# A change to a kernel

A Trainium2 kernel in raw Bass for eight cores. Each change is traced through the code before it is run; then its result is given, and at the end why.

## The inputs

From the reference program:

~~~python
kernel_name = 'mk_seq_preln_d1_jaxref_1024_db268a'
def setup_inputs(seed: int = 0):
    np.random.seed(seed)
    _w = jnp.asarray
    def _L0_attn_setup():
        import jax, jax.numpy as jnp
        import numpy as np
        NUM_HEADS = 1
        LN_EPS = 1e-05
        key = jax.random.key(seed)
        ks = jax.random.split(key, 4)
        B, L, D = (8, 4096, 1024)
        x = jax.random.normal(ks[0], (B, L, D), dtype=jnp.float32)
        qkv_w = jax.random.normal(ks[1], (3 * D, D), dtype=jnp.float32) * np.float32(np.sqrt(1.0 / D))
        qkv_b = jnp.zeros((3 * D,), dtype=jnp.float32)
        proj_w = jax.random.normal(ks[2], (D, D), dtype=jnp.float32) * np.float32(np.sqrt(1.0 / D))
        proj_b = jnp.zeros((D,), dtype=jnp.float32)
        return {'x': x, 'norm_w': jnp.ones((D,), dtype=jnp.float32), 'norm_b': jnp.zeros((D,), dtype=jnp.float32), 'qkv_w': qkv_w, 'qkv_b': qkv_b, 'proj_w': proj_w, 'proj_b': proj_b}
    _L0_attn_in = _L0_attn_setup()
    def _L0_ffn_setup():
        import jax, jax.numpy as jnp
        import numpy as np
        MANT_BITS = 8
        _PWL_X = jnp.linspace(-4.0, 4.0, 33, dtype=jnp.float32)
        _PWL_Y = 0.5 * _PWL_X * (1.0 + jax.lax.erf(_PWL_X / jnp.sqrt(jnp.float32(2.0))))
        def float2fix(x, mantissa_bits):
            s = jnp.float32(2.0 ** mantissa_bits)
            q = jnp.round(x * s) / s
            return x + jax.lax.stop_gradient(q - x)
        def pwlin_gelu_basic(x, mantissa_bits_in, mantissa_bits_out):
            xq = float2fix(x, mantissa_bits_in)
            y = jnp.interp(xq, _PWL_X, _PWL_Y)
            y = jnp.where(xq > 4.0, xq, jnp.where(xq < -4.0, jnp.float32(0.0), y))
            return float2fix(y, mantissa_bits_out)
        key = jax.random.key(seed)
        k_x, k_w1, k_b1, k_w2, k_b2 = jax.random.split(key, 5)
        dim, ff_dim = (1024, 4096)
        B, S = (32, 512)
        sc1 = 1.0 / np.sqrt(dim)
        sc2 = 1.0 / np.sqrt(ff_dim)
        return {'x': jax.random.normal(k_x, (B, S, dim), dtype=jnp.float32), 'w1': jax.random.uniform(k_w1, (dim, ff_dim), jnp.float32, -sc1, sc1), 'b1': jax.random.uniform(k_b1, (ff_dim,), jnp.float32, -sc1, sc1), 'w2': jax.random.uniform(k_w2, (ff_dim, dim), jnp.float32, -sc2, sc2), 'b2': jax.random.uniform(k_b2, (dim,), jnp.float32, -sc2, sc2)}
    _L0_ffn_in = _L0_ffn_setup()
    _d = {
        "L0_attn_x": _L0_attn_in["x"],
        "L0_attn_norm_w": _L0_attn_in["norm_w"],
        "L0_attn_norm_b": _L0_attn_in["norm_b"],
        "L0_attn_qkv_w": _L0_attn_in["qkv_w"],
        "L0_attn_qkv_b": _L0_attn_in["qkv_b"],
        "L0_attn_proj_w": _L0_attn_in["proj_w"],
        "L0_attn_proj_b": _L0_attn_in["proj_b"],
        "L0_ffn_w1": _L0_ffn_in["w1"],
        "L0_ffn_b1": _L0_ffn_in["b1"],
        "L0_ffn_w2": _L0_ffn_in["w2"],
        "L0_ffn_b2": _L0_ffn_in["b2"],
    }
    _x0 = _d["L0_attn_x"]
    _d["L0_attn_x"] = jax.random.normal(jax.random.fold_in(jax.random.key(seed), 1), (16, 2048, 1024), dtype=_x0.dtype)
    del _x0
    return _d
~~~

## The kernel

This version passes the check below. Parts that the changes do not touch are left out, as marked.

~~~python
import contextlib
import numpy as np
import ml_dtypes
import concourse.bass as bass
import concourse.mybir as mybir
from concourse.bass_utils import run_bass_kernel_spmd
F32 = mybir.dt.float32
BF16 = mybir.dt.bfloat16
I32 = mybir.dt.int32
AF = mybir.ActivationFunctionType
ALU = mybir.AluOpType
AX = mybir.AxisListType
T = 4096
TB = 2048
NB = 16
D = 1024
FF = 4096
NF = 32
LAG = 4
SCALE = float(np.float32(1.0) / np.float32(np.sqrt(np.float32(2048.0))))
EPS = 1e-5
BASE = 1152
CAP = 229344
OFF_Z = BASE
OFF_WQ = OFF_Z + 32768
OFF_WK = OFF_WQ + 16384
OFF_P = OFF_WK + 16384
OFF_GW = OFF_P + 16384
OFF_WV = OFF_GW + 16384
OFF_TM = OFF_WV + 16384
OFF_ZT = OFF_TM + 16384
OFF_N = OFF_ZT + 32768
OFF_EZ = OFF_N + 16384
OFF_RING = OFF_EZ + 4096
OFF_RB = OFF_RING + 6 * 4096
OFF_NW = OFF_RB + 4096
OFF_ROWS = OFF_NW + 4096
OFF_BVR = OFF_ROWS + 4096
OFF_SMALL = OFF_BVR + 2048
DTB = {F32: 4, BF16: 2, I32: 4}
LO = [0, 1, 2, 3]
HI = [4, 5, 6, 7]
XB = [LO, HI]
YB = [HI, LO]
G_GROUPS = [(0, 512, 1024, 0, 0), (1, 640, 1024, 1, 0), (7, 896, 1024, 1, 384), (2, 768, 1024, 2, 0),
            (6, 768, 1024, 2, 256), (3, 896, 1024, 3, 0), (5, 640, 1024, 3, 128), (3, 384, 896, 4, 0),
            (2, 256, 768, 5, 0), (4, 512, 1024, 6, 0), (1, 128, 640, 7, 0), (0, 0, 512, 8, 0)]
G_BANK = [[0, 1, 2, 3, 7, 6, 0, 5, 4], [3, 4, 5, 6, 7, 0, 1, 2, 3]]
TR_PLACE = {7: (1, 0), 6: (2, 0), 5: (3, 0), 4: (0, 0), 3: (0, 512), 2: (3, 640), 1: (2, 768)}
def build_program():
    nc = bass.Bass("TRN2", target_bir_lowering=False, dynamic_dma_scratch_size=1024)
    def din(name, shape, dtype=F32):
        return nc.dram_tensor(name, shape, dtype, kind="ExternalInput").ap()
# ... lines 54 to 69 left out
    ys = nc.dram_tensor("ys", [T, D], F32, kind="ExternalOutput").ap()
    zscr = nc.dram_tensor("zscr", [T, D], BF16, kind="Internal").ap()
    z2scr = nc.dram_tensor("z2scr", [T, D], BF16, kind="Internal").ap()
    x1scr = nc.dram_tensor("x1scr", [T, D], F32, kind="Internal").ap()
    with contextlib.ExitStack() as stack:
        E = stack.enter_context
        def sb(name, shape, dtype, off):
            need = DTB[dtype]
            for s_ in shape[1:]:
                need *= s_
            assert off + need <= CAP, (name, off, need)
            return nc.alloc_sbuf_tensor_at(name, list(shape), dtype, offset=off)
        Z = sb("Z", [128, 16, 1024], BF16, OFF_Z)
# ... lines 83 to 102 left out
        b2b = sb("b2b", [128, 1024], F32, OFF_RB)
# ... lines 104 to 106 left out
        bvr = sb("bvr", [128, 8, 128], BF16, OFF_BVR)
        w1 = sb("w1", [128, 32, 1024], BF16, OFF_Z)
        w2 = sb("w2", [128, 32, 1024], BF16, OFF_P)
        yt = sb("yt", [128, 32, 512], BF16, OFF_ZT)
        z2cm = [sb("z2cmA", [128, 8, 512], BF16, OFF_NW), sb("z2cmB", [128, 8, 512], BF16, OFF_RING)]
        ub = [sb(f"ub{i}", [128, 512], I32, OFF_RING + 8192 + 2048 * i) for i in range(2)]
        xh = [sb(f"xh{i}", [128, 512], F32, OFF_RING + 12288 + 2048 * i) for i in range(6)]
        kb = [sb(f"kb{i}", [128, 512], I32, OFF_N + 10240 * i) for i in range(2)]
        mb_ = [sb(f"mb{i}", [128, 512], F32, OFF_N + 10240 * i) for i in range(2)]
        ab = [sb(f"ab{i}", [128, 512], I32, OFF_N + 10240 * i + 2048) for i in range(2)]
        rb_ = [sb(f"rbits{i}", [128, 512], I32, OFF_N + 10240 * i + 4096) for i in range(2)]
        ga = [sb(f"ga{i}", [128, 512], F32, OFF_N + 10240 * i + 6144) for i in range(2)]
        gb = [sb(f"gb{i}", [128, 512], F32, OFF_N + 10240 * i + 8192) for i in range(2)]
        small_next = [OFF_SMALL]
        def small(name, shape, dtype=F32):
            need = DTB[dtype]
            for s_ in shape[1:]:
                need *= s_
            off = small_next[0]
            small_next[0] = off + (need + 31) // 32 * 32
            return sb(name, shape, dtype, off)
# ... lines 128 to 130 left out
        b1x = small("b1x", [128, 32])
# ... lines 132 to 156 left out
        c025 = small("c025", [128, 1])
        ones = small("ones", [128, 1])
        pf = E(nc.psum_tensor("pf", [128, 4096], F32))
        def bank(i, n=512, off=0):
            return pf[:, 512 * i + off:512 * i + off + n]
        def bank16(i):
            return pf[:, 512 * i:512 * (i + 1)].bitcast(BF16)
        names = ["d_const", "d_nwb", "d_nbb", "d_rows", "d_pb", "d_b2", "d_zst", "d_zt",
                 "pe_g", "pe_tr", "pe_t1", "pe_sum", "pe_mv", "pe_s", "pe_m", "pe_n", "pe_rb", "pe_out",
                 "pe_h", "pe_o",
                 "v_set", "v_bn", "v_st", "v_sr", "v_nms", "v_ap", "v_a12", "v_g", "v_t1", "v_sc", "v_col", "v_rows",
                 "v_max", "v_mb", "v_bv", "v_bvs", "v_bvr", "v_rc", "v_w", "v_m", "v_n", "v_rb",
                 "v_x1", "v_bn2", "v_st2", "v_sr2", "v_nms2", "v_ar", "v_mul", "v_h", "v_u", "v_o",
                 "a_sd", "a_z", "a_wq", "a_sdx", "a_tr", "a_t1", "a_exp", "a_m", "a_n", "a_tl", "a_sd2",
                 "a_z2", "a_k", "a_g", "a_i",
                 "g_acc", "g_wk", "g_p", "g_wv", "g_rb", "g_w1", "g_w2", "g_d", "g_b2"]
        S = {n: E(nc.semaphore(n)) for n in names}
        d_ring = [E(nc.semaphore(f"d_ring{i}")) for i in range(6)]
        d_x1st = [E(nc.semaphore(f"d_x1st{i}")) for i in range(4)]
        d_z2st = [E(nc.semaphore(f"d_z2st{i}")) for i in range(2)]
        d_z2cm = [E(nc.semaphore(f"d_z2cm{i}")) for i in range(2)]
        d_xh = [E(nc.semaphore(f"d_xh{i}")) for i in range(6)]
        d_out = [E(nc.semaphore(f"d_out{i}")) for i in range(6)]
        U_X0, U_WQ, U_WK, U_P, U_WV, U_X1 = 0, 16, 24, 32, 40, 48
        U_O = [64, 128]
        U_W1, U_W2A, U_W2B = 80, 112, 144
        def landed(eng, u):
            eng.wait_ge(d_ring[u % 6], 16 * (u // 6 + 1))
        def sync_program(s):
            def load(u, src):
                s.dma_start(out=ring[u % 6][:], in_=src).then_inc(d_ring[u % 6], 16)
            def store_z(t):
                s.dma_start(out=zscr[128 * t:128 * (t + 1), :], in_=Z[:, t % 16, :]).then_inc(S["d_zst"], 16)
            def load_zt(b):
                for j in range(8):
                    s.dma_start(out=zt[:, j, :], in_=zscr[TB * b:TB * (b + 1), 128 * j:128 * (j + 1)],
                                transpose=True).then_inc(S["d_zt"], 16)
            def load_z2cm(c):
                for j in range(8):
                    s.dma_start(out=z2cm[c % 2][:, j, :],
                                in_=z2scr[512 * c:512 * (c + 1), 128 * j:128 * (j + 1)],
                                transpose=True).then_inc(d_z2cm[c % 2], 16)
            def x_tile(g):
                return xs[128 * g:128 * (g + 1), :]
# ... lines 201 to 291 left out
            s.wait_ge(S["g_rb"], 32)
            s.dma_start(out=b2b[:], in_=b2b_h).then_inc(S["d_b2"], 16)
            for k in range(10):
                s.wait_ge(S["g_w2"], 16 + k + 1)
# ... lines 296 to 299 left out
            for i in range(2):
                s.wait_ge(d_z2st[i], 256)
            def half_tile(ap, c, k):
                r = 128 * (4 * c + k % 4)
                return ap[r:r + 128, 512 * (k // 4):512 * (k // 4 + 1)]
            for c in range(8):
                if c < 7:
                    if c >= 1:
                        s.wait_ge(S["pe_h"], 32 * c)
                    load_z2cm(c + 1)
                for k in range(6):
                    n = 8 * c + k
                    if n >= 6:
                        s.wait_ge(d_out[n % 6], 16 * (n // 6))
                    s.dma_start(out=xh[n % 6][:], in_=half_tile(x1scr, c, k)).then_inc(d_xh[n % 6], 16)
                for k in range(8):
                    n = 8 * c + k
                    s.wait_ge(S["v_o"], n + 1)
                    s.dma_start(out=half_tile(ys, c, k), in_=xh[n % 6][:]).then_inc(d_out[n % 6], 16)
                    if k in (2, 3):
                        n2 = 8 * c + k + 4
                        s.wait_ge(d_out[n2 % 6], 16 * (n2 // 6))
                        s.dma_start(out=xh[n2 % 6][:], in_=half_tile(x1scr, c, k + 4)).then_inc(d_xh[n2 % 6], 16)
            for i in range(6):
                s.wait_ge(d_out[i], 16 * len(range(i, 64, 6)))
        def tensor_program(t):
            def g_mm(b, idx, tile, start, stop):
                row, c0, c1, gb_, off = G_GROUPS[idx]
                first = off == 0
                return t.matmul(bank(G_BANK[b][gb_], c1 - c0, off), Z[:, tile, 128 * row:128 * (row + 1)],
                                Z[:, tile, c0:c1], start=start, stop=stop, skip_group_check=not first)
            def transposes(b, j):
                if j == 7 or b == 1:
                    t.wait_ge(S["d_const"], 48)
                bk, off = TR_PLACE[j]
                out = bank16(bk)
                for i in range(j):
                    mm = t.transpose(out[:, off + 128 * i:off + 128 * (i + 1)], gm[:, i, 128 * j:128 * (j + 1)],
                                     ident[:])
                mm.then_inc(S["pe_tr"], 1)
            def col_sums(b, bk):
                t.wait_ge(S["g_acc"], 15 * (b + 1))
                for j in range(8):
                    mm = t.matmul(bank(bk, 1, j), acc[:, 128 * j:128 * (j + 1)], ones[:], start=True, stop=True)
                mm.then_inc(S["pe_sum"], 1)
            def t1_tile(b, i):
# ... lines 346 to 348 left out
                if i >= 4:
                    q = i - 4
                    t.wait_ge(S["v_t1"] if q % 2 else S["a_t1"], 8 * b + q // 2 + 1)
                for j in range(8):
                    if b == 0 and h == 0 and d == 7:
# ... lines 354 to 388 left out
            def wait_m(b, i):
                t.wait_ge(S["v_m"] if i % 2 else S["a_m"], 8 * b + i // 2 + 1)
# ... lines 391 to 409 left out
            def wait_n_slot(b, s):
                if s in (8, 9):
                    t.wait_ge(S["v_rb"], 2 * b + s - 7)
                else:
                    j = s if s < 8 else s - 2
                    t.wait_ge(S["v_n"] if j % 2 else S["a_n"], 8 * b + j // 2 + 1)
# ... lines 416 to 447 left out
            def out_tile(b, m):
                g = 16 * b + m
                pair = YB[b][2 * (m % 2)]
                if m >= 2:
                    t.wait_ge(S["v_x1"], g - 1)
                for d in range(8):
                    for h in range(2):
                        mm = t.matmul(bank(pair + h), zt[:, d, 128 * m:128 * (m + 1)],
                                      nn[:, d, 512 * h:512 * (h + 1)], start=(d == 0), stop=(d == 7))
                mm.then_inc(S["pe_out"], 1)
            def wait_n_all(b):
                t.wait_ge(S["a_n"], 8 * (b + 1))
                t.wait_ge(S["v_n"], 8 * (b + 1))
                t.wait_ge(S["d_zt"], 128 * (b + 1))
# ... lines 462 to 527 left out
            for i in range(16):
                t1_tile(1, i)
            t.wait_ge(S["v_x1"], 16)
            matvecs(1)
            scores(1)
# ... lines 533 to 536 left out
            for m in range(16):
                out_tile(1, m)
            def w1_col(ft, j):
                o = 512 * (j % 2) + 128 * (ft % 4)
                return slice(o, o + 128)
            def ffn2(c, ft, tt, h, bk):
                return t.matmul(bank(bk), yt[:, ft, 128 * tt:128 * (tt + 1)], w2[:, ft, 512 * h:512 * (h + 1)],
                                start=(ft == 0), stop=(ft == 31))
            def ffn2_first(c, ft):
                t.wait_ge(S["a_i"], 32 * c + ft + 1)
                if c == 0:
                    t.wait_ge(S["g_w2"], ft + 1)
                for tt in range(4):
                    if ft == 0 and c >= 1:
                        t.wait_ge(S["v_u"], 8 * (c - 1) + 4 + tt + 1)
                    elif ft == 0 and tt == 0:
                        t.wait_ge(S["v_x1"], 32)
                    mm = ffn2(c, ft, tt, 0, XB[c % 2][tt])
                    if ft == 31:
                        mm.then_inc(S["pe_o"], 1)
            for c in range(8):
                hb = YB[c % 2]
                if c == 0:
                    t.wait_ge(S["g_w1"], 32)
                t.wait_ge(d_z2cm[c % 2], 128 * (c // 2 + 1))
                for ft in range(32):
                    n = 32 * c + ft
                    if ft >= 4:
                        t.wait_ge(S["a_k"], n - 3)
                    elif c >= 1:
                        t.wait_ge(S["v_u"], 8 * (c - 1) + ft + 1)
                    for j in range(8):
                        mm = t.matmul(bank(hb[ft % 4]), w1[:, 4 * (ft // 4) + j // 2, w1_col(ft, j)],
                                      z2cm[c % 2][:, j, :], start=(j == 0), stop=(j == 7))
                    mm.then_inc(S["pe_h"], 1)
                    if ft >= LAG:
                        ffn2_first(c, ft - LAG)
                t.wait_ge(S["a_k"], 32 * c + 29)
                for ft in range(32 - LAG):
                    ffn2(c, ft, 0, 1, hb[0])
                for ft in range(32 - LAG, 32):
                    ffn2_first(c, ft)
                for ft in range(32 - LAG, 32):
                    mm = ffn2(c, ft, 0, 1, hb[0])
                mm.then_inc(S["pe_o"], 1)
                t.wait_ge(S["a_k"], 32 * c + 32)
                for tt in range(1, 4):
                    for ft in range(32):
                        mm = ffn2(c, ft, tt, 1, hb[tt])
                    mm.then_inc(S["pe_o"], 1)
        def vector_program(v):
            v.memset(ceps[:], EPS)
            v.memset(ceps2[:], EPS * EPS)
            v.memset(c025[:], 0.25)
            v.memset(ones[:], 1.0).then_inc(S["v_set"], 1)
            def stats(g, u):
                landed(v, u)
                if g >= 2:
                    v.wait_ge(S["v_st"], g - 1)
                for h in range(2):
                    v.bn_stats(out=bn[g % 2][:, h, :], in_=ring[u % 6][:, 512 * h:512 * (h + 1)]
                               ).then_inc(S["v_bn"], 1)
                v.wait_ge(S["v_bn"], 2 * g + 2)
                v.bn_aggr(out=mv[:, g, :], in_=bn[g % 2][:]).then_inc(S["v_st"], 1)
            def finish_stats(g):
                v.wait_ge(S["a_sd"], g + 1)
                v.reciprocal(out=sr[:, g:g + 1], in_=sd[:, g:g + 1]).then_inc(S["v_sr"], 1)
                v.wait_ge(S["v_sr"], g + 1)
                v.scalar_tensor_tensor(out=nms[:, g:g + 1], in0=mv[:, g, 0:1], scalar=-1.0, in1=sr[:, g:g + 1],
                                       op0=ALU.mult, op1=ALU.mult).then_inc(S["v_nms"], 1)
            def residual_scales(b):
                o = slice(16 * b, 16 * (b + 1))
                v.wait_ge(S["a_sdx"], b + 1)
                v.reciprocal(out=sx[:, o], in_=sdx[:, o]).then_inc(S["v_ap"], 1)
                v.wait_ge(S["v_ap"], b + 1)
                v.tensor_scalar(out=A1[:, o], in0=sx[:, o], scalar1=1.0, scalar2=None, op0=ALU.add)
                v.scalar_tensor_tensor(out=A2[:, o], in0=mv[:, o, 0], scalar=-1.0, in1=sx[:, o],
                                       op0=ALU.mult, op1=ALU.mult).then_inc(S["v_a12"], 1)
            def gram_evict(b):
                if b == 0:
# ... lines 617 to 627 left out
            def t1_evict(b, i):
                h, d = i // 8, 7 - i % 8
                v.wait_ge(S["pe_t1"], 16 * b + i + 1)
                v.tensor_copy(out=t1m[:, d, 512 * h:512 * (h + 1)],
                              in_=bank(YB[b][3 - i % 4])).then_inc(S["v_t1"], 1)
# ... lines 633 to 675 left out
            def bias_v(j):
                u = U_WV + j
                landed(v, u)
                if j == 0:
                    v.wait_ge(S["d_nbb"], 16)
                v.scalar_tensor_tensor(out=junk[:], in0=ring[u % 6][:], scalar=1.0, in1=nbb[:], op0=ALU.mult,
                                       op1=ALU.mult, accum_out=bvn[:, j:j + 1]).then_inc(S["v_bv"], 1)
            def bias_v_rows():
                v.wait_ge(S["v_bv"], 8)
                v.tensor_tensor(out=bvs[:], in0=bvn[:], in1=bvc, op=ALU.add).then_inc(S["v_bvs"], 1)
                v.wait_ge(S["v_bvs"], 1)
                for j in range(8):
                    v.tensor_scalar(out=bvr[:, j, :], in0=ident[:], scalar1=0.0, scalar2=bvs[:, j:j + 1],
                                    op0=ALU.mult, op1=ALU.add).then_inc(S["v_bvr"], 1)
            def m_evict(b, i):
                v.wait_ge(S["pe_m"], 16 * b + i + 1)
                v.tensor_copy(out=mm_[:, i // 2, 512 * (i % 2):512 * (i % 2 + 1)],
                              in_=bank((XB[b] + YB[b])[i % 8])).then_inc(S["v_m"], 1)
            def n_evict(b, i):
                s = i if i < 8 else i + 2
                v.wait_ge(S["pe_n"], 16 * b + i + 1)
                v.tensor_scalar(out=nn[:, i // 2, 512 * (i % 2):512 * (i % 2 + 1)],
                                in0=bank((XB[b] + YB[b])[s % 8]), scalar1=nwc[:, i // 2:i // 2 + 1],
                                scalar2=None, op0=ALU.mult).then_inc(S["v_n"], 1)
            def rb_evict(b):
                v.wait_ge(S["d_pb"], 16 * (b + 1))
                for h in range(2):
                    v.wait_ge(S["pe_rb"], 2 * b + h + 1)
                    v.tensor_tensor(out=rbb[:, 512 * h:512 * (h + 1)], in0=bank(XB[b][h]),
                                    in1=rbb[:, 512 * h:512 * (h + 1)], op=ALU.add).then_inc(S["v_rb"], 1)
            def x1_tile(b, m):
                g = 16 * b + m
                pair = YB[b][2 * (m % 2)]
                v.wait_ge(S["pe_out"], g + 1)
                v.wait_ge(S["g_rb"], g + 1)
                v.tensor_tensor(out=xo[g % 4][:], in0=pf[:, 512 * pair:512 * pair + 1024], in1=xo[g % 4][:],
                                op=ALU.add).then_inc(S["v_x1"], 1)
            def x1_scale(g):
                v.wait_ge(S["a_sd2"], g + 1)
                v.reciprocal(out=sr2[:, g:g + 1], in_=sd2[:, g:g + 1]).then_inc(S["v_sr2"], 1)
                v.wait_ge(S["v_sr2"], g + 1)
                v.scalar_tensor_tensor(out=nms2[:, g:g + 1], in0=mv2[:, g, 0:1], scalar=-1.0, in1=sr2[:, g:g + 1],
                                       op0=ALU.mult, op1=ALU.mult).then_inc(S["v_nms2"], 1)
            def x1_stats(g):
                v.wait_ge(S["v_x1"], g + 1)
                if g >= 2:
                    v.wait_ge(S["v_st2"], g - 1)
                else:
                    v.wait_ge(S["v_st"], 32)
                for h in range(2):
                    v.bn_stats(out=bn[g % 2][:, h, :], in_=xo[g % 4][:, 512 * h:512 * (h + 1)]
                               ).then_inc(S["v_bn2"], 1)
                v.wait_ge(S["v_bn2"], 2 * g + 2)
                v.bn_aggr(out=mv2[:, g, :], in_=bn[g % 2][:]).then_inc(S["v_st2"], 1)
            def out_stage(b):
                for m in range(16):
                    x1_tile(b, m)
                    if m >= 1:
                        x1_scale(16 * b + m - 1)
                    x1_stats(16 * b + m)
                x1_scale(16 * b + 15)
# ... lines 737 to 789 left out
            out_stage(1)
            v.tensor_scalar(out=b1x[:], in0=b1c, scalar1=256.0, scalar2=None, op0=ALU.mult).then_inc(S["v_set"], 1)
            def split_bits(n):
                p = n % 2
                v.wait_ge(S["a_k"], n + 1)
                if n >= 2:
                    v.wait_ge(S["a_i"], n - 1)
                v.tensor_scalar(out=ab[p][:], in0=kb[p][:], scalar1=-64, scalar2=None, op0=ALU.bitwise_and)
                v.tensor_scalar(out=rb_[p][:], in0=kb[p][:], scalar1=63, scalar2=None,
                                op0=ALU.bitwise_and).then_inc(S["v_ar"], 1)
            def interpolate(n):
                p = n % 2
                v.wait_ge(S["g_d"], n + 1)
                v.scalar_tensor_tensor(out=mb_[p][:], in0=rb_[p][:], scalar=4.0, in1=gb[p][:], op0=ALU.mult,
                                       op1=ALU.mult).then_inc(S["v_mul"], 1)
                v.wait_ge(S["v_mul"], n + 1)
                v.scalar_tensor_tensor(out=ab[p][:], in0=ga[p][:], scalar=256.0, in1=mb_[p][:], op0=ALU.mult,
                                       op1=ALU.add).then_inc(S["v_h"], 1)
            def out_half(c, k):
                n = 8 * c + k
                h, tt = k // 4, k % 4
                bk = (YB if h else XB)[c % 2][tt]
                v.wait_ge(S["pe_o"], n + 1)
                if n == 0:
                    v.wait_ge(S["g_b2"], 1)
                    v.wait_ge(S["g_w2"], 32)
                if n >= 2:
                    v.wait_ge(S["v_o"], n - 1)
                v.tensor_tensor(out=ub[n % 2][:], in0=bank(bk), in1=b2b[:, 512 * h:512 * (h + 1)],
                                op=ALU.add).then_inc(S["v_u"], 1)
                v.wait_ge(S["v_u"], n + 1)
                v.wait_ge(d_xh[n % 6], 16 * (n // 6 + 1))
                v.scalar_tensor_tensor(out=xh[n % 6][:], in0=ub[n % 2][:], scalar=float(2.0 ** -8),
                                       in1=xh[n % 6][:], op0=ALU.mult, op1=ALU.add).then_inc(S["v_o"], 1)
            for c in range(8):
                for ft in range(33):
                    if ft < 32:
                        split_bits(32 * c + ft)
                    if ft >= 1:
                        interpolate(32 * c + ft - 1)
                for k in range(8):
                    out_half(c, k)
        def scalar_program(a):
            a.wait_ge(S["v_set"], 1)
            def std(g):
                a.wait_ge(S["v_st"], g + 1)
                a.activation(out=sd[:, g:g + 1], in_=mv[:, g, 1:2], func=AF.Sqrt, bias=ceps2[:],
                             scale=float(1.0 + EPS)).then_inc(S["a_sd"], 1)
            def normalise(g, u):
                a.wait_ge(S["v_nms"], g + 1)
                landed(a, u)
                if g == 16:
                    a.wait_ge(S["pe_g"], 12)
                    a.wait_ge(S["d_zst"], 256)
                    a.wait_ge(S["g_acc"], 15)
                a.activation(out=Z[:, g % 16, :], in_=ring[u % 6][:], func=AF.Identity, bias=nms[:, g:g + 1],
                             scale=sr[:, g:g + 1]).then_inc(S["a_z"], 1)
            def std_residual(b):
                o = slice(16 * b, 16 * (b + 1))
                a.wait_ge(S["v_st"], 16 * (b + 1))
                a.activation(out=sdx[:, o], in_=mv[:, o, 1], func=AF.Sqrt, bias=ceps[:],
                             scale=1.0).then_inc(S["a_sdx"], 1)
            def mirror(b, j):
                bk, off = TR_PLACE[j]
                a.wait_ge(S["pe_tr"], 7 * b + 8 - j)
                a.activation(out=gm[:, j, 0:128 * j], in_=bank16(bk)[:, off:off + 128 * j], func=AF.Copy,
                             scale=1.0).then_inc(S["a_tr"], 1)
            def t1_evict(b, i):
                h, d = i // 8, 7 - i % 8
                a.wait_ge(S["pe_t1"], 16 * b + i + 1)
                a.activation(out=t1m[:, d, 512 * h:512 * (h + 1)], in_=bank(YB[b][3 - i % 4]), func=AF.Copy,
                             scale=1.0).then_inc(S["a_t1"], 1)
            def exponentials(b):
                if b == 0:
# ... lines 864 to 876 left out
            def m_evict(b, i):
                a.wait_ge(S["pe_m"], 16 * b + i + 1)
                a.activation(out=mm_[:, i // 2, 512 * (i % 2):512 * (i % 2 + 1)],
                             in_=bank((XB[b] + YB[b])[i % 8]), func=AF.Copy, scale=1.0).then_inc(S["a_m"], 1)
            def n_evict(b, i):
                s = i if i < 8 else i + 2
                a.wait_ge(S["pe_n"], 16 * b + i + 1)
                if i == 0:
                    a.wait_ge(S["v_bv"], 8)
                    a.wait_ge(S["v_rows"], 4 * (b + 1))
                a.activation(out=nn[:, i // 2, 512 * (i % 2):512 * (i % 2 + 1)],
                             in_=bank((XB[b] + YB[b])[s % 8]), func=AF.Copy,
                             scale=nwc[:, i // 2:i // 2 + 1]).then_inc(S["a_n"], 1)
# ... lines 890 to 902 left out
            def std2(g):
                a.wait_ge(S["v_st2"], g + 1)
                a.activation(out=sd2[:, g:g + 1], in_=mv2[:, g, 1:2], func=AF.Sqrt, bias=ceps[:],
                             scale=1.0).then_inc(S["a_sd2"], 1)
            def normalise2(b, g):
                m = g - 16 * b
                a.wait_ge(S["v_nms2"], g + 1)
                if m == 0:
                    a.wait_ge(S["pe_sum"], 2)
                    a.wait_ge(S["v_w"], 8 * (b + 1))
                if m >= 2:
                    a.wait_ge(d_z2st[g % 2], 128 * b + 16 * (m // 2))
                a.activation(out=z2b[g % 2][:], in_=xo[g % 4][:], func=AF.Identity, bias=nms2[:, g:g + 1],
                             scale=sr2[:, g:g + 1]).then_inc(S["a_z2"], 1)
            def out_stage(b):
                residual(b, 0)
                residual(b, 1)
                for m in range(17):
                    if m + 2 < 16:
                        residual(b, m + 2)
                    if m < 16:
                        std2(16 * b + m)
                    if m >= 1:
                        normalise2(b, 16 * b + m - 1)
                    if b == 0 and m == 2:
                        for j in (7, 6, 5, 4):
                            mirror(1, j)
                    if b == 0 and m == 4:
                        for j in (3, 2, 1):
                            mirror(1, j)
# ... lines 933 to 972 left out
            a.wait_ge(S["v_set"], 2)
            a.wait_ge(d_z2st[0], 256)
            a.wait_ge(d_z2st[1], 256)
            for c in range(8):
                for ft in range(34):
                    if ft < 32:
                        n = 32 * c + ft
                        p = n % 2
                        a.wait_ge(S["pe_h"], n + 1)
                        if n >= 2:
                            a.wait_ge(S["v_h"], n - 1)
                        a.activation(out=kb[p][:], in_=bank(YB[c % 2][ft % 4]), func=AF.Identity,
                                     bias=b1x[:, ft:ft + 1], scale=256.0).then_inc(S["a_k"], 1)
                    if 1 <= ft < 33:
                        n = 32 * c + ft - 1
                        p = n % 2
                        a.wait_ge(S["v_ar"], n + 1)
                        a.activation(out=ga[p][:], in_=ab[p][:], func=AF.Gelu, scale=float(2.0 ** -8))
                        a.activation(out=gb[p][:], in_=ab[p][:], func=AF.Gelu, bias=c025[:],
                                     scale=float(2.0 ** -8)).then_inc(S["a_g"], 1)
                    if ft >= 2:
                        n = 32 * c + ft - 2
                        p = n % 2
                        a.wait_ge(S["v_h"], n + 1)
                        a.activation(out=yt[:, ft - 2, :], in_=ab[p][:], func=AF.Copy,
                                     scale=1.0).then_inc(S["a_i"], 1)
        def gpsimd_program(g_):
            def accumulate(b):
                if b == 1:
                    g_.wait_ge(S["v_w"], 8)
                for k in range(15):
                    t0 = k + 1
                    g_.wait_ge(S["a_z"], 16 * b + t0 + 1)
                    if k >= 1:
                        g_.wait_ge(S["g_acc"], 15 * b + k)
                    g_.tensor_tensor(out=acc[:], in0=Z[:, 0, :] if k == 0 else acc[:], in1=Z[:, t0, :],
                                     op=ALU.add).then_inc(S["g_acc"], 1)
            def cast(dst, u, sem):
                landed(g_, u)
                g_.tensor_copy(out=dst, in_=ring[u % 6][:]).then_inc(S[sem], 1)
            def add_rows(b):
                g_.wait_ge(S["v_rb"], 2 * (b + 1))
                for m in range(16):
                    g = 16 * b + m
                    g_.wait_ge(S["a_tl"], g + 1)
                    g_.tensor_tensor(out=xo[g % 4][:], in0=xo[g % 4][:], in1=rbb[:],
                                     op=ALU.add).then_inc(S["g_rb"], 1)
            accumulate(0)
            for j in range(8):
                cast(wk[:, j, :], U_WK + j, "g_wk")
            for j in range(8):
                cast(pw[:, j, :], U_P + j, "g_p")
            for j in range(8):
                cast(wv[:, j, :], U_WV + j, "g_wv")
            accumulate(1)
            add_rows(0)
            g_.wait_ge(S["pe_g"], 24)
            g_.wait_ge(S["d_zst"], 512)
            for k in range(32):
                if k == 16:
                    g_.wait_ge(S["pe_mv"], 8)
                if k == 24:
                    g_.wait_ge(S["pe_s"], 16)
                cast(w1[:, k, :], U_W1 + k, "g_w1")
            g_.wait_ge(S["pe_m"], 32)
            for k in range(16):
                cast(w2[:, k, :], U_W2A + k, "g_w2")
            add_rows(1)
            g_.wait_ge(S["pe_n"], 32)
            for k in range(8):
                cast(w2[:, 16 + k, :], U_W2B + k, "g_w2")
            for i in range(4):
                g_.wait_ge(d_x1st[i], 128)
            g_.wait_ge(S["a_z2"], 32)
            cast(w2[:, 24, :], U_W2B + 8, "g_w2")
            g_.wait_ge(S["d_b2"], 16)
            g_.tensor_scalar(out=b2b[:], in0=b2b[:], scalar1=256.0, scalar2=None, op0=ALU.mult).then_inc(S["g_b2"], 1)
            for n in range(256):
                p = n % 2
                g_.wait_ge(S["a_g"], n + 1)
                g_.tensor_tensor(out=gb[p][:], in0=gb[p][:], in1=ga[p][:], op=ALU.subtract).then_inc(S["g_d"], 1)
                if n < 7:
                    cast(w2[:, 25 + n, :], U_W2B + 9 + n, "g_w2")
        blk = E(nc.Block())
# ... lines 1057 to 1062 left out
_CACHE = {}
def kernel(L0_attn_x, L0_attn_norm_w, L0_attn_norm_b, L0_attn_qkv_w, L0_attn_qkv_b,
           L0_attn_proj_w, L0_attn_proj_b, L0_ffn_w1, L0_ffn_b1, L0_ffn_w2, L0_ffn_b2):
    def f32(a):
        return np.ascontiguousarray(np.asarray(a, dtype=np.float32))
# ... lines 1068 to 1071 left out
    w1, b1, w2, b2 = f32(L0_ffn_w1), f32(L0_ffn_b1), f32(L0_ffn_w2), f32(L0_ffn_b2)
    def bcast(row):
        return np.ascontiguousarray(np.broadcast_to(row[None, :], (128, D)))
    def col(vec):
        return vec.reshape(-1, 128).T
# ... lines 1077 to 1104 left out
~~~

## The check

Each version is built for the chip and then run in the instruction-level simulator with its race detector on. The run must end, and the outputs must be finite and agree with the reference within bounds. A version can fail by a data race, a semaphore race, a deadlock, NaN or inf, wrong values, a read of memory that it has not written, or a refusal by the build. The simulator fills memory that was never written with NaN and refuses most reads of bytes that still belong to an earlier tile.

## Change 1, to the kernel above

~~~diff
--- before.py
+++ after.py
@@ -107,16 +107,15 @@
         bvr = sb("bvr", [128, 8, 128], BF16, OFF_BVR)
         w1 = sb("w1", [128, 32, 1024], BF16, OFF_Z)
         w2 = sb("w2", [128, 32, 1024], BF16, OFF_P)
-        yt = sb("yt", [128, 32, 512], BF16, OFF_ZT)
+        yt = sb("yt", [128, 8, 4, 4, 128], BF16, OFF_ZT)
         z2cm = [sb("z2cmA", [128, 8, 512], BF16, OFF_NW), sb("z2cmB", [128, 8, 512], BF16, OFF_RING)]
         ub = [sb(f"ub{i}", [128, 512], I32, OFF_RING + 8192 + 2048 * i) for i in range(2)]
         xh = [sb(f"xh{i}", [128, 512], F32, OFF_RING + 12288 + 2048 * i) for i in range(6)]
-        kb = [sb(f"kb{i}", [128, 512], I32, OFF_N + 10240 * i) for i in range(2)]
-        mb_ = [sb(f"mb{i}", [128, 512], F32, OFF_N + 10240 * i) for i in range(2)]
-        ab = [sb(f"ab{i}", [128, 512], I32, OFF_N + 10240 * i + 2048) for i in range(2)]
-        rb_ = [sb(f"rbits{i}", [128, 512], I32, OFF_N + 10240 * i + 4096) for i in range(2)]
-        ga = [sb(f"ga{i}", [128, 512], F32, OFF_N + 10240 * i + 6144) for i in range(2)]
-        gb = [sb(f"gb{i}", [128, 512], F32, OFF_N + 10240 * i + 8192) for i in range(2)]
+        kb = [sb(f"kb{i}", [128, 512], I32, OFF_N + 2048 * i) for i in range(3)]
+        hb_off = [OFF_N + 6144, OFF_N + 8192, OFF_N + 10240, OFF_BVR]
+        rbits = [sb(f"rbits{i}", [128, 512], I32, hb_off[i]) for i in range(4)]
+        ga = [sb(f"ga{i}", [128, 512], F32, OFF_N + 12288 + 2048 * i) for i in range(2)]
+        gb = [sb(f"gb{i}", [128, 512], F32, OFF_N + 16384 + 2048 * i) for i in range(2)]
         small_next = [OFF_SMALL]
         def small(name, shape, dtype=F32):
             need = DTB[dtype]
@@ -163,10 +162,10 @@
             return pf[:, 512 * i:512 * (i + 1)].bitcast(BF16)
         names = ["d_const", "d_nwb", "d_nbb", "d_rows", "d_pb", "d_b2", "d_zst", "d_zt",
                  "pe_g", "pe_tr", "pe_t1", "pe_sum", "pe_mv", "pe_s", "pe_m", "pe_n", "pe_rb", "pe_out",
-                 "pe_h", "pe_o",
+                 "pe_h", "pe_y", "pe_o",
                  "v_set", "v_bn", "v_st", "v_sr", "v_nms", "v_ap", "v_a12", "v_g", "v_t1", "v_sc", "v_col", "v_rows",
                  "v_max", "v_mb", "v_bv", "v_bvs", "v_bvr", "v_rc", "v_w", "v_m", "v_n", "v_rb",
-                 "v_x1", "v_bn2", "v_st2", "v_sr2", "v_nms2", "v_ar", "v_mul", "v_h", "v_u", "v_o",
+                 "v_x1", "v_bn2", "v_st2", "v_sr2", "v_nms2", "v_bits", "v_ar", "v_mul", "v_h", "v_u", "v_o",
                  "a_sd", "a_z", "a_wq", "a_sdx", "a_tr", "a_t1", "a_exp", "a_m", "a_n", "a_tl", "a_sd2",
                  "a_z2", "a_k", "a_g", "a_i",
                  "g_acc", "g_wk", "g_p", "g_wv", "g_rb", "g_w1", "g_w2", "g_d", "g_b2"]
@@ -302,24 +301,22 @@
             def half_tile(ap, c, k):
                 r = 128 * (4 * c + k % 4)
                 return ap[r:r + 128, 512 * (k // 4):512 * (k // 4 + 1)]
-            for c in range(8):
-                if c < 7:
-                    if c >= 1:
-                        s.wait_ge(S["pe_h"], 32 * c)
+            def load_half(n):
+                if n >= 6:
+                    s.wait_ge(d_out[n % 6], 16 * (n // 6))
+                s.dma_start(out=xh[n % 6][:], in_=half_tile(x1scr, n // 8, n % 8)).then_inc(d_xh[n % 6], 16)
+            load_z2cm(1)
+            for n in range(4):
+                load_half(n)
+            for n in range(64):
+                c, k = n // 8, n % 8
+                if k == 0 and 1 <= c < 7:
+                    s.wait_ge(S["pe_h"], 32 * c)
                     load_z2cm(c + 1)
-                for k in range(6):
-                    n = 8 * c + k
-                    if n >= 6:
-                        s.wait_ge(d_out[n % 6], 16 * (n // 6))
-                    s.dma_start(out=xh[n % 6][:], in_=half_tile(x1scr, c, k)).then_inc(d_xh[n % 6], 16)
-                for k in range(8):
-                    n = 8 * c + k
-                    s.wait_ge(S["v_o"], n + 1)
-                    s.dma_start(out=half_tile(ys, c, k), in_=xh[n % 6][:]).then_inc(d_out[n % 6], 16)
-                    if k in (2, 3):
-                        n2 = 8 * c + k + 4
-                        s.wait_ge(d_out[n2 % 6], 16 * (n2 // 6))
-                        s.dma_start(out=xh[n2 % 6][:], in_=half_tile(x1scr, c, k + 4)).then_inc(d_xh[n2 % 6], 16)
+                if n + 4 < 64:
+                    load_half(n + 4)
+                s.wait_ge(S["v_o"], n + 1)
+                s.dma_start(out=half_tile(ys, c, k), in_=xh[n % 6][:]).then_inc(d_out[n % 6], 16)
             for i in range(6):
                 s.wait_ge(d_out[i], 16 * len(range(i, 64, 6)))
         def tensor_program(t):
@@ -539,51 +536,72 @@
             def w1_col(ft, j):
                 o = 512 * (j % 2) + 128 * (ft % 4)
                 return slice(o, o + 128)
-            def ffn2(c, ft, tt, h, bk):
-                return t.matmul(bank(bk), yt[:, ft, 128 * tt:128 * (tt + 1)], w2[:, ft, 512 * h:512 * (h + 1)],
-                                start=(ft == 0), stop=(ft == 31))
-            def ffn2_first(c, ft):
+            H_BANKS, HALF1_BANKS = [4, 5], [6, 7]
+            def y_tile(c, ft, tt):
+                q, r = ft // 8, ft % 8
+                return yt[:, r, q, tt, :] if c % 2 == 0 else yt[:, r, tt, q, :]
+            def ffn1(c, ft):
+                n = 32 * c + ft
+                if n >= 2:
+                    t.wait_ge(S["a_k"], n - 1)
+                for j in range(8):
+                    mm = t.matmul(bank(H_BANKS[n % 2]), w1[:, 4 * (ft // 4) + j // 2, w1_col(ft, j)],
+                                  z2cm[c % 2][:, j, :], start=(j == 0), stop=(j == 7))
+                mm.then_inc(S["pe_h"], 1)
+            def first_half(c, ft):
                 t.wait_ge(S["a_i"], 32 * c + ft + 1)
                 if c == 0:
                     t.wait_ge(S["g_w2"], ft + 1)
                 for tt in range(4):
                     if ft == 0 and c >= 1:
-                        t.wait_ge(S["v_u"], 8 * (c - 1) + 4 + tt + 1)
+                        t.wait_ge(S["v_u"], 8 * (c - 1) + tt + 1)
                     elif ft == 0 and tt == 0:
                         t.wait_ge(S["v_x1"], 32)
-                    mm = ffn2(c, ft, tt, 0, XB[c % 2][tt])
+                    mm = t.matmul(bank(tt), y_tile(c, ft, tt), w2[:, ft, 0:512], start=(ft == 0), stop=(ft == 31))
                     if ft == 31:
                         mm.then_inc(S["pe_o"], 1)
+            def second_half(c, tt, r):
+                if r == 0:
+                    if tt >= 2:
+                        t.wait_ge(S["v_u"], 8 * c + 4 + tt - 1)
+                    elif c >= 1:
+                        t.wait_ge(S["v_u"], 8 * (c - 1) + 4 + tt + 3)
+                if tt == 0:
+                    t.wait_ge(S["a_i"], 32 * c + 24 + r + 1)
+                for q in range(4):
+                    mm = t.matmul(bank(HALF1_BANKS[tt % 2]), y_tile(c, 8 * q + r, tt), w2[:, 8 * q + r, 512:1024],
+                                  start=(r == 0 and q == 0), stop=(r == 7 and q == 3))
+                mm.then_inc(S["pe_o"] if r == 7 else S["pe_y"], 1)
+                if r == 7:
+                    t.nop().then_inc(S["pe_y"], 1)
             for c in range(8):
-                hb = YB[c % 2]
                 if c == 0:
                     t.wait_ge(S["g_w1"], 32)
                 t.wait_ge(d_z2cm[c % 2], 128 * (c // 2 + 1))
                 for ft in range(32):
-                    n = 32 * c + ft
-                    if ft >= 4:
-                        t.wait_ge(S["a_k"], n - 3)
-                    elif c >= 1:
-                        t.wait_ge(S["v_u"], 8 * (c - 1) + ft + 1)
-                    for j in range(8):
-                        mm = t.matmul(bank(hb[ft % 4]), w1[:, 4 * (ft // 4) + j // 2, w1_col(ft, j)],
-                                      z2cm[c % 2][:, j, :], start=(j == 0), stop=(j == 7))
-                    mm.then_inc(S["pe_h"], 1)
-                    if ft >= LAG:
-                        ffn2_first(c, ft - LAG)
-                t.wait_ge(S["a_k"], 32 * c + 29)
-                for ft in range(32 - LAG):
-                    ffn2(c, ft, 0, 1, hb[0])
-                for ft in range(32 - LAG, 32):
-                    ffn2_first(c, ft)
-                for ft in range(32 - LAG, 32):
-                    mm = ffn2(c, ft, 0, 1, hb[0])
-                mm.then_inc(S["pe_o"], 1)
-                t.wait_ge(S["a_k"], 32 * c + 32)
-                for tt in range(1, 4):
-                    for ft in range(32):
-                        mm = ffn2(c, ft, tt, 1, hb[tt])
-                    mm.then_inc(S["pe_o"], 1)
+                    ffn1(c, ft)
+                    if c >= 1:
+                        second_half(c - 1, ft // 8, ft % 8)
+                    if ft < LAG:
+                        if c >= 1:
+                            first_half(c - 1, 32 - LAG + ft)
+                    elif ft == LAG + 2:
+                        first_half(c, 0)
+                        first_half(c, 1)
+                    elif ft == LAG + 3:
+                        first_half(c, 2)
+                        first_half(c, 3)
+                    elif ft >= LAG + 4:
+                        first_half(c, ft - LAG)
+            for r in range(4):
+                second_half(7, 0, r)
+            for ft in range(32 - LAG, 32):
+                first_half(7, ft)
+            for r in range(4, 8):
+                second_half(7, 0, r)
+            for tt in range(1, 4):
+                for r in range(8):
+                    second_half(7, tt, r)
         def vector_program(v):
             v.memset(ceps[:], EPS)
             v.memset(ceps2[:], EPS * EPS)
@@ -790,45 +808,51 @@
             out_stage(1)
             v.tensor_scalar(out=b1x[:], in0=b1c, scalar1=256.0, scalar2=None, op0=ALU.mult).then_inc(S["v_set"], 1)
             def split_bits(n):
-                p = n % 2
                 v.wait_ge(S["a_k"], n + 1)
-                if n >= 2:
-                    v.wait_ge(S["a_i"], n - 1)
-                v.tensor_scalar(out=ab[p][:], in0=kb[p][:], scalar1=-64, scalar2=None, op0=ALU.bitwise_and)
-                v.tensor_scalar(out=rb_[p][:], in0=kb[p][:], scalar1=63, scalar2=None,
+                if n >= 4:
+                    v.wait_ge(S["a_i"], n - 3)
+                v.tensor_scalar(out=rbits[n % 4][:], in0=kb[n % 3][:], scalar1=63, scalar2=None,
+                                op0=ALU.bitwise_and).then_inc(S["v_bits"], 1)
+                v.wait_ge(S["v_bits"], n + 1)
+                v.tensor_scalar(out=kb[n % 3][:], in0=kb[n % 3][:], scalar1=-64, scalar2=None,
                                 op0=ALU.bitwise_and).then_inc(S["v_ar"], 1)
             def interpolate(n):
-                p = n % 2
                 v.wait_ge(S["g_d"], n + 1)
-                v.scalar_tensor_tensor(out=mb_[p][:], in0=rb_[p][:], scalar=4.0, in1=gb[p][:], op0=ALU.mult,
-                                       op1=ALU.mult).then_inc(S["v_mul"], 1)
+                v.scalar_tensor_tensor(out=gb[n % 2][:], in0=rbits[n % 4][:], scalar=4.0, in1=gb[n % 2][:],
+                                       op0=ALU.mult, op1=ALU.mult).then_inc(S["v_mul"], 1)
                 v.wait_ge(S["v_mul"], n + 1)
-                v.scalar_tensor_tensor(out=ab[p][:], in0=ga[p][:], scalar=256.0, in1=mb_[p][:], op0=ALU.mult,
-                                       op1=ALU.add).then_inc(S["v_h"], 1)
-            def out_half(c, k):
-                n = 8 * c + k
-                h, tt = k // 4, k % 4
-                bk = (YB if h else XB)[c % 2][tt]
+                v.scalar_tensor_tensor(out=rbits[n % 4][:], in0=ga[n % 2][:], scalar=256.0, in1=gb[n % 2][:],
+                                       op0=ALU.mult, op1=ALU.add).then_inc(S["v_h"], 1)
+            def out_half(n):
+                h, tt = (n % 8) // 4, n % 4
                 v.wait_ge(S["pe_o"], n + 1)
                 if n == 0:
                     v.wait_ge(S["g_b2"], 1)
                     v.wait_ge(S["g_w2"], 32)
                 if n >= 2:
                     v.wait_ge(S["v_o"], n - 1)
-                v.tensor_tensor(out=ub[n % 2][:], in0=bank(bk), in1=b2b[:, 512 * h:512 * (h + 1)],
-                                op=ALU.add).then_inc(S["v_u"], 1)
+                v.tensor_tensor(out=ub[n % 2][:], in0=bank(6 + tt % 2 if h else tt),
+                                in1=b2b[:, 512 * h:512 * (h + 1)], op=ALU.add).then_inc(S["v_u"], 1)
                 v.wait_ge(S["v_u"], n + 1)
                 v.wait_ge(d_xh[n % 6], 16 * (n // 6 + 1))
                 v.scalar_tensor_tensor(out=xh[n % 6][:], in0=ub[n % 2][:], scalar=float(2.0 ** -8),
                                        in1=xh[n % 6][:], op0=ALU.mult, op1=ALU.add).then_inc(S["v_o"], 1)
-            for c in range(8):
-                for ft in range(33):
-                    if ft < 32:
-                        split_bits(32 * c + ft)
-                    if ft >= 1:
-                        interpolate(32 * c + ft - 1)
-                for k in range(8):
-                    out_half(c, k)
+            for n in range(257):
+                if n < 256:
+                    split_bits(n)
+                if n >= 1:
+                    interpolate(n - 1)
+                c, ft = n // 32, n % 32
+                if n < 256:
+                    if c >= 2 and ft == 0:
+                        out_half(8 * (c - 2) + 7)
+                    elif c >= 1 and ft in (4, 5):
+                        out_half(8 * (c - 1) + 2 * (ft - 4))
+                        out_half(8 * (c - 1) + 2 * (ft - 4) + 1)
+                    elif c >= 1 and ft in (8, 16, 24):
+                        out_half(8 * (c - 1) + 3 + ft // 8)
+            for n in range(55, 64):
+                out_half(n)
         def scalar_program(a):
             a.wait_ge(S["v_set"], 1)
             def std(g):
@@ -973,29 +997,30 @@
             a.wait_ge(S["v_set"], 2)
             a.wait_ge(d_z2st[0], 256)
             a.wait_ge(d_z2st[1], 256)
-            for c in range(8):
-                for ft in range(34):
-                    if ft < 32:
-                        n = 32 * c + ft
-                        p = n % 2
-                        a.wait_ge(S["pe_h"], n + 1)
-                        if n >= 2:
-                            a.wait_ge(S["v_h"], n - 1)
-                        a.activation(out=kb[p][:], in_=bank(YB[c % 2][ft % 4]), func=AF.Identity,
-                                     bias=b1x[:, ft:ft + 1], scale=256.0).then_inc(S["a_k"], 1)
-                    if 1 <= ft < 33:
-                        n = 32 * c + ft - 1
-                        p = n % 2
-                        a.wait_ge(S["v_ar"], n + 1)
-                        a.activation(out=ga[p][:], in_=ab[p][:], func=AF.Gelu, scale=float(2.0 ** -8))
-                        a.activation(out=gb[p][:], in_=ab[p][:], func=AF.Gelu, bias=c025[:],
-                                     scale=float(2.0 ** -8)).then_inc(S["a_g"], 1)
-                    if ft >= 2:
-                        n = 32 * c + ft - 2
-                        p = n % 2
-                        a.wait_ge(S["v_h"], n + 1)
-                        a.activation(out=yt[:, ft - 2, :], in_=ab[p][:], func=AF.Copy,
-                                     scale=1.0).then_inc(S["a_i"], 1)
+            for n in range(258):
+                if n < 256:
+                    a.wait_ge(S["pe_h"], n + 1)
+                    if n >= 3:
+                        a.wait_ge(S["a_g"], n - 2)
+                    a.activation(out=kb[n % 3][:], in_=bank(4 + n % 2), func=AF.Identity,
+                                 bias=b1x[:, n % 32:n % 32 + 1], scale=256.0).then_inc(S["a_k"], 1)
+                if 1 <= n < 257:
+                    e = n - 1
+                    a.wait_ge(S["v_ar"], e + 1)
+                    if e >= 2:
+                        a.wait_ge(S["v_h"], e - 1)
+                    a.activation(out=ga[e % 2][:], in_=kb[e % 3][:], func=AF.Gelu, scale=float(2.0 ** -8))
+                    a.activation(out=gb[e % 2][:], in_=kb[e % 3][:], func=AF.Gelu, bias=c025[:],
+                                 scale=float(2.0 ** -8)).then_inc(S["a_g"], 1)
+                if n >= 2:
+                    e = n - 2
+                    c, q, r = e // 32, e % 32 // 8, e % 8
+                    a.wait_ge(S["v_h"], e + 1)
+                    if c >= 1:
+                        a.wait_ge(S["pe_y"], e - 31)
+                    a.activation(out=yt[:, r, q, :, :] if c % 2 == 0 else yt[:, r, :, q, :],
+                                 in_=rbits[e % 4][:].rearrange("p (a b) -> p a b", a=4), func=AF.Copy,
+                                 scale=1.0).then_inc(S["a_i"], 1)
         def gpsimd_program(g_):
             def accumulate(b):
                 if b == 1:
@@ -1048,9 +1073,9 @@
             g_.wait_ge(S["d_b2"], 16)
             g_.tensor_scalar(out=b2b[:], in0=b2b[:], scalar1=256.0, scalar2=None, op0=ALU.mult).then_inc(S["g_b2"], 1)
             for n in range(256):
-                p = n % 2
                 g_.wait_ge(S["a_g"], n + 1)
-                g_.tensor_tensor(out=gb[p][:], in0=gb[p][:], in1=ga[p][:], op=ALU.subtract).then_inc(S["g_d"], 1)
+                g_.tensor_tensor(out=gb[n % 2][:], in0=gb[n % 2][:], in1=ga[n % 2][:],
+                                 op=ALU.subtract).then_inc(S["g_d"], 1)
                 if n < 7:
                     cast(w2[:, 25 + n, :], U_W2B + 9 + n, "g_w2")
         blk = E(nc.Block())
~~~

### Trace

1. The diff, in order.
- Buffers: `yt` becomes [128, 8, 4, 4, 128]. `kb` has 3 slots, and `ab`/`mb_` are removed. `rbits` has 4 slots, one of them at OFF_BVR. `ga`/`gb` are moved.
- Semaphores `pe_y` and `v_bits` are new.
- Sync: one loop over 64 output halves, with the loads four ahead. `load_z2cm(c + 1)` moves inside it at `k == 0`.
- Tensor: `ffn1` uses banks 4 and 5, `first_half` banks 0 to 3, `second_half` banks 6 and 7. The second half of chunk c-1 runs inside chunk c.
- Vector: `split_bits` and `interpolate` work in place, and `out_half` is spread over later iterations.
- Scalar: a flat loop to 258, with a wait on `pe_y`.
- GpSimd: only the indexing is spelled out.

2. Space. `yt` is 8*4*4*128*2 = 32768 bytes, as before. From OFF_N: `kb` takes 0 to 6144, `rbits` 0 to 2 take 6144 to 12288, `ga` 12288 to 16384, and `gb` 16384 to 20480. That is exactly OFF_RING, since N is 16384 bytes and EZ 4096. `rbits[3]` takes 2048 bytes at OFF_BVR and ends at OFF_SMALL. No overlap arises.

3. Small rings.
- `kb[n % 3]` is rewritten after `a_g >= n - 2`, so the Gelu reads of item n-3 are done.
- `rbits[n % 4]` is rewritten after `a_i >= n - 3`, which covers item n-4.
- `ga`/`gb` for e wait `v_h >= e - 1`, which covers item e-2.
- The in-place mask of `kb` follows `v_bits >= n + 1`, and Gelu follows `v_ar`.
These close.

4. `yt` layout. Even chunks store (r, q, tt) and odd chunks (r, tt, q). Item e = 32c+8q+r writes all four column blocks of its slot, which in the older layout are tile tt=q for rows r, 8+r, 16+r and 24+r. Their last second-half reader is `second_half(c-1, q, r)`, number 32(c-1)+8q+r+1 = e-31 in `pe_y`. For e=32 the wait is 1, for e=47 it is 16, for e=255 it is 224. Is a first-half reader later? `first_half(c-1, 28)` is issued at ft=0, before `second_half(c-1, 0, 4)` at ft=4, and `first_half(c-1, 31)` at ft=3, before r=7. Matmuls complete in program order by the Trainium skill's TensorE page. The layout holds where the increment is a matmul's.

5. The `pe_y` increment at r=7. The lines are `mm.then_inc(S["pe_o"] if r == 7 else S["pe_y"], 1)` and `t.nop().then_inc(S["pe_y"], 1)`. The Trainium skill's PSUM page says a nop is a sequencer instruction whose increment may fire while the preceding matmul is still in flight. At c=1, ft=7 the nop can raise `pe_y` before `second_half(0, 0, 7)` ends, and scalar's e=39 waits `pe_y >= 8` and then rewrites those bytes. By that increment alone this is a possible hazard on hardware. Scalar also needs `v_h >= 40`, which follows ffn1 of item 39, issued just ahead of those matmuls, through several engines. It stays open as a possible fault.

6. PSUM reuse.
- Banks 0 to 3: `first_half(c, 0)` waits v_u up to 8(c-1)+4, the four first-half evictions of chunk c-1.
- Banks 6 and 7: tt=2 waits 8c+5, tt=3 waits 8c+6. tt=0 of the next chunk waits 8(c-1)+7, and tt=1 waits 8(c-1)+8. Each is the previous user's eviction.
- Banks 4 and 5: `a_k >= n - 1` covers item n-2.
- At entry, tensor has waited in `wait_n_all(1)` for `a_n` and `v_n` to reach 16, so the old residents of 4 and 5 are evicted.
Closed.

7. Weights. `second_half(0, 0, r)` reads w2 up to 24+r. `first_half(0, 27)` has waited for 28 casts before chunk 1, and `first_half(0, 31)` at ft=3 waits for 32, before r=4 at ft=4 reads row 28. Closed.

8. Output order. `pe_o` rises for chunk c-1 four times at ft=3, then at ft=7, 15, 23 and 31 of chunk c. Vector takes k=0 to 3 at ft=4 and 5, then k=4, 5, 6 at ft=8, 16, 24. It takes k=7 at ft=0 of chunk c+1, by `if c >= 2 and ft == 0: out_half(8 * (c - 2) + 7)`. The tail takes 55 to 63. The set is complete, and the order matches.

9. Scalar against tensor in the steady loop. At step n tensor needs at most `a_i >= n - 3`, which scalar gives in its iteration n-2 after `pe_h >= n - 1` and `pe_y >= n - 35`. Both come from earlier tensor steps. No cycle arises there.

10. Sync loop. Does the store order delay anything the tensor queue needs? For n=0 to 7 sync loads half n+4, then does `s.wait_ge(S["v_o"], n + 1)` and stores. Slot reuse is sound: load n+4 waits for store n-2. At n=7 the wait is `v_o >= 8`. Only at n=8 (c=1, k=0) does it run `s.wait_ge(S["pe_h"], 32 * c)` and `load_z2cm(2)`. Previously the load of chunk c+1 preceded only waits on chunk c's outputs, and chunk c-1's outputs finished before vector entered chunk c.

11. Who gives `v_o` its eighth increment? It is `out_half(7)`. In the new vector loop that is c-2=0, so iteration n=64. Inside it `split_bits(64)` comes first, and it does `v.wait_ge(S["a_k"], 65)`.

12. Who gives `a_k` 65? Scalar's n=64, after `a.wait_ge(S["pe_h"], 65)`. Who gives `pe_h` 65? `ffn1(2, 0)`. Before it tensor does `t.wait_ge(d_z2cm[c % 2], 128 * (c // 2 + 1))`, with c=2: `d_z2cm[0] >= 256`. Chunk 0's eight transposes give 8*16 = 128, and the other 128 are `load_z2cm(2)`, behind sync's `v_o >= 8`. The left-out sync lines stand before this loop. The passing code issued chunk 2's load only from the loop, and the changed loop issues it at n=8.

13. The cycle closes: sync waits `v_o >= 8`; vector stands at `a_k >= 65` before `out_half(7)`; scalar at `pe_h >= 65`; tensor at `d_z2cm[0] >= 256`; the missing DMAs are behind sync. GpSimd waits for `a_g` 65 and cannot help. Could `out_half(7)` run earlier on another path? The `elif` branches in chunk 1 give 0 to 3 at ft=4 and 5 and 4, 5, 6 at ft=8, 16, 24, and the tail starts at 55. None gives 7, so the cycle does not depend on timing.

14. Weighing. Layout, rings, banks and counts hold. The nop increment of step 5 is a possible race, but only if the order is read as unsafe. The cycle of steps 10 to 13 is certain on every schedule, at the start of chunk 2. The forecast is a deadlock: the run should stop with sync at `v_o` 8 and tensor at `d_z2cm[0]` 256.

Verdict before the run: it deadlocks (chance of passing: 3 in 100).

### Result

The version deadlocked.

~~~text
DeadlockException: Deadlock detected!
simulate(): machine quiescent with 5 timeline(s) still parked — deadlock:
  Core 0: PE waits for SP, SP waits for DVE, DVE waits for ACT, ACT waits for PE.
  Core 0: PE is stuck at I-4631 (EventSemaphore, just before kernel.py:548): d_z2cm0 (Sem190) is 128 and must be >= 256. SP I-715 (DmaTransposeAnt, kernel.py:195) would add 16, but comes 3 instructions after I-712, where SP is stuck; 23 more instructions would add to it.
  Core 0: SP is stuck at I-712 (EventSemaphore, just before kernel.py:319): v_o (Sem153) is 7 and must be >= 8. DVE I-10103 (TensorScalarPtr, kernel.py:838) would add 1, but comes 14 instructions after I-10089, where DVE is stuck; 56 more instructions would add to it.
  Core 0: DVE is stuck at I-10089 (EventSemaphore, just before kernel.py:814): a_k (Sem166) is 64 and must be >= 65. ACT I-13405 (Activation, kernel.py:1005) would add 1, but comes 2 instructions after I-13403, where ACT is stuck; 191 more instructions would add to it.
  Core 0: ACT is stuck at I-13403 (EventSemaphore, just before kernel.py:1005): pe_h (Sem118) is 64 and must be >= 65. PE I-4640 (Matmult, kernel.py:548) would add 1, but comes 9 instructions after I-4631, where PE is stuck; 191 more instructions would add to it.
  Core 0: PL is stuck at I-15805 (EventSemaphore, just before kernel.py:1077): a_g (Sem167) is 63 and must be >= 64. ACT I-13409 (Activation, kernel.py:1013) would add 1, but comes 6 instructions after I-13403, where ACT is stuck; 192 more instructions would add to it.
~~~

## Trying a fix

Steps 10 to 13 found it: PE holds `d_z2cm0` at 128 of 256, SP `v_o` at 7 of 8, DVE `a_k` and ACT `pe_h` at 64 of 65. Chunk c+2's load must precede store 8c+7's wait. Step 5's unsafe `nop` increment is mended too.

~~~diff
--- before.py
+++ after.py
@@ -311,7 +311,7 @@
             for n in range(64):
                 c, k = n // 8, n % 8
-                if k == 0 and 1 <= c < 7:
-                    s.wait_ge(S["pe_h"], 32 * c)
-                    load_z2cm(c + 1)
+                if k == 7 and c < 6:
+                    s.wait_ge(S["pe_h"], 32 * (c + 1))
+                    load_z2cm(c + 2)
                 if n + 4 < 64:
                     load_half(n + 4)
@@ -573,6 +573,4 @@
                                   start=(r == 0 and q == 0), stop=(r == 7 and q == 3))
                 mm.then_inc(S["pe_o"] if r == 7 else S["pe_y"], 1)
-                if r == 7:
-                    t.nop().then_inc(S["pe_y"], 1)
             for c in range(8):
                 if c == 0:
@@ -1018,5 +1016,8 @@
                     a.wait_ge(S["v_h"], e + 1)
                     if c >= 1:
-                        a.wait_ge(S["pe_y"], e - 31)
+                        if r == 7:
+                            a.wait_ge(S["pe_o"], 8 * (c - 1) + 5 + q)
+                        else:
+                            a.wait_ge(S["pe_y"], 7 * (e // 8 - 4) + r + 1)
                     a.activation(out=yt[:, r, q, :, :] if c % 2 == 0 else yt[:, r, :, q, :],
                                  in_=rbits[e % 4][:].rearrange("p (a b) -> p a b", a=4), func=AF.Copy,
~~~

At n=7 sync has passed `v_o >= 7`, given in vector iteration 56, so `pe_h >= 32` holds and `load_z2cm(2)` goes out before `v_o >= 8`. Later chunks follow alike, up to chunk 7. `pe_y` now counts seven matmuls per tile: e=40 waits 8, while e=39 waits `pe_o >= 5`. The new risks are a wrong count and a race in later chunks that the deadlock hid; both counts check against the issue order. Chance of passing: 88 in 100.

The patched version passed the check.

The run confirms that the cycle is gone and no race is reported; it was not run on a chip. The patch cures the fault. It leaves a wait that the buffer does not need: chunk c+2's transposes still stand behind `v_o >= 8c + 7`, though `pe_h >= 32 * (c + 1)` alone frees their buffer. By the code `k == 4` would also serve; that was not run. The `nop` hunk was not tested alone, so its need is not proven.

## Why change 1 failed

The rule: in an in-order queue, a load that a later chunk needs must not stand behind a wait whose increment comes only after the step of that chunk that needs the load.

The kernel before the change also waited for `v_o` between these loads. It was protected because vector ran all eight `out_half(c, k)` of a chunk before the next chunk's `split_bits`. A chip would hang too: the waits are in the program itself, and the Trainium skill's page on debugging hangs names unsatisfiable semaphore waits as a cause.

The trace in hindsight. The forecast was right. Steps 10 to 13 decided it.

One number is false. Step 13: "GpSimd waits for `a_g` 65". Scalar stops at `pe_h >= 65` before the Gelu of item 63, so `a_g` is 63 and GpSimd waits for 64. The cycle is unaffected.

Step 12's 128 from chunk 0 rested on left-out sync lines; the message confirms it. Step 6's entry argument also leans on left-out lines.

Step 5's doubt about `t.nop().then_inc(S["pe_y"], 1)` is not settled by these runs. The patched version no longer has that line: for r=7 scalar waits on `pe_o`, which the matmul itself increments. Whether the nop alone would fail is not run.

To carry over. When an output step is postponed into a later chunk's loop, follow the queue that waits for that output and check that no load needed before that output step can run stands behind the wait. Compute the first index at which the delayed step runs and what must precede it.
